# A change to a kernel

A Trainium2 kernel in raw Bass. Each change is traced through the code before it is run; then its result is given, and at the end why.

## The inputs

From the reference program:

~~~python
kernel_name = 'mk_gnn_resnorm_d2_gnn_r32_2d070c'
~~~

The reference program's inputs, by name, type and shape:

~~~text
x: float32 [3125, 64]
src: int32 [53125]
dst: int32 [53125]
edge_attr_3: float32 [53125, 3]
edge_attr_64: float32 [53125, 64]
L0_gnn_W: float32 [8, 64, 64]
L0_gnn_root: float32 [64, 64]
L0_gnn_gamma: float32 [64]
L0_gnn_beta: float32 [64]
L1_gnn_W1: float32 [64, 128]
L1_gnn_b1: float32 [128]
L1_gnn_W2: float32 [128, 64]
L1_gnn_b2: float32 [64]
L1_gnn_bn_gamma: float32 [64]
L1_gnn_bn_beta: float32 [64]
~~~

## The kernel

This version passes the check below. Parts that the changes do not touch are left out, as marked.

~~~python
import math
from contextlib import ExitStack
import concourse.bass as bass
from concourse import mybir
F32 = mybir.dt.float32
I32 = mybir.dt.int32
I16 = mybir.dt.int16
U8 = mybir.dt.uint8
F8 = mybir.dt.float8e4
BF16 = mybir.dt.bfloat16
ALU = mybir.AluOpType
ACT = mybir.ActivationFunctionType
AX = mybir.AxisListType
def gnn_two_layers(nc, x, src, dst, ea3, ea64, wk_d, root_d, gamma0, beta0,
                   w1_d, b1_d, w2_d, b2_d, gamma1, beta1, out):
    P = 128
    N, C = x.shape
    E = src.shape[0]
    NK = wk_d.shape[0]
    HID = w1_d.shape[1]
    D = ea3.shape[1]
    SLOTS = 4
    CH = 8
    T = -(-E // (P * CH * SLOTS)) * CH * SLOTS
    NCH = T // CH
    AHEAD = SLOTS
    STEP = 2
    IDXS = STEP * CH
    GATHERED = CH // 2 * 16
    LEAD_TRIPS = 4
    WIN = 12
    KIN = NK + 1
    ZW = KIN * WIN
    RW = CH * WIN
    NR = -(-(N + WIN) // RW)
    NPAD = NR * RW
    PN = 125
    EVEN = PN // 16 * 16
    NT = N // PN
    TPB = 7
    NB = -(-NT // TPB)
    NQ = -(-NT // 4)
    FULL = E // P
    REST = E - FULL * P
    BLK = -(-T // P)
    LASTROWS = FULL - (BLK - 1) * P
    TB = T - (BLK - 1) * P
    GROUP = 2
    GWIN = 20
    PAIRS = NT * GWIN
    G = T // GROUP
    GPC = CH // GROUP
    NA = -(-(N + GWIN) // 4) * 4
    MB = 2
    KEPT = 2 * MB
    TPA = 4
    AB = TPA * PN
    NAB = -(-N // AB)
    SPLIT = 3
    OVER_AT = 3
    WARM = 12
    TPP = 2 * TPA
    HIGH_BITS = -0x0F0F0F10
    COUNT_SCALE = 512.0
    NOWHERE = -8192.0
    MAGIC = 12582912.0
    EPS = 1e-5
# ... lines 68 to 71 left out
    with ctx:
        def sb(name, shape, dt=F32):
            return ctx.enter_context(nc.sbuf_tensor(name, shape, dt))
        def sem(name):
            return ctx.enter_context(nc.semaphore(name))
# ... lines 77 to 118 left out
        zero = sb("zero", [P, 1])
        ident = sb("ident", [P, P])
        ones = sb("ones", [P, P])
        iota_i = pair[:, 0, 0:2, :].rearrange("p t w -> p (t w)").bitcast(I32)
# ... lines 123 to 164 left out
        table = basis[0:PN, :, :].rearrange("p t k -> p (t k)").bitcast(BF16)[:, 0:NT * SPLIT * C].rearrange(
            "p (t c) -> p t c", c=SPLIT * C)
        h_c = basis[:, :, :].rearrange("p t k -> p (t k)")[:, 0:NB * AB].rearrange("p (q n) -> p q n", q=NB)
        x1_dram = nc.dram_tensor("x1_scratch", (N, C), F32).ap()
        ps = ctx.enter_context(nc.psum_tensor("ps", [P, 8, 512], F32))
# ... lines 170 to 227 left out
        hc_ready, stats_ready, moments_ready, terms_ready = (
            sem("hc_ready"), sem("stats_ready"), sem("moments_ready"), sem("terms_ready"))
# ... lines 230 to 234 left out
        hid_ps_ready, hid_ready, h1_ps_ready = sem("hid_ps_ready"), sem("hid_ready"), sem("h1_ps_ready")
# ... lines 236 to 238 left out
        block = ctx.enter_context(nc.Block())
        def upper_halves(a):
            lead = [slice(None)] * (len(a.shape) - 1)
            return a.bitcast(BF16)[(*lead, slice(1, None, 2))]
        def node_major(a):
            return a.rearrange("(t p) c -> p t c", p=PN)
        def bank_tiles(layer, b):
            if layer == 0:
                return range(max(0, NT - (NB - b) * TPB), NT - (NB - 1 - b) * TPB)
            return range(b * TPP, min((b + 1) * TPP, NT))
        def tiles_of(a, layer, b):
            ts = bank_tiles(layer, b)
            return a[:, ts[0]:ts[-1] + 1, :]
        def nodes_of(v, layer, b):
            ts = bank_tiles(layer, b)
            return v[:, ts[0]:ts[-1] + 1]
        def halves_of(q):
            return [max(0, min(AB, N - (2 * q + half) * AB)) for half in range(2)]
        def partitions_of(q):
            return P if halves_of(q)[1] else C
        nodes_by_half = [sum(halves_of(q)[half] for q in range(NB)) for half in range(2)]
        JOIN = math.sqrt(nodes_by_half[0] * nodes_by_half[1]) / N
        def hid_bank(b):
            return (7, 0)[b % 2]
        def turned_bank(q):
            return (5, 6, 0, 1)[q]
        def by_channel(q):
            return h_c[0:partitions_of(q), q, 0:halves_of(q)[0]]
        ea64_full = ea64[0:FULL * P, :].rearrange("(t p) c -> p t c", p=P)
        adj8 = adj[:, :, :].bitcast(F8)
        @block.sync
        def _(sp):
            sp.wait_ge(pads_set, 3)
            def load_rows(tile, d, loaded, per):
                lead = (BLK - 1) * P * P
                view = d if per == 1 else d.rearrange("e d -> (e d)")
                sp.dma_start(tile[:, 0:BLK - 1], view[0:lead * per].rearrange(
                    "(b r k) -> r b k", b=BLK - 1, r=P)).then_inc(loaded, 16)
                sp.dma_start(tile[0:LASTROWS, BLK - 1], view[lead * per:FULL * P * per].rearrange(
                    "(r k) -> r k", r=LASTROWS)).then_inc(loaded, 16)
                sp.dma_start(tile[LASTROWS:LASTROWS + 1, BLK - 1, 0:REST * per],
                             view[FULL * P * per:E * per].rearrange("(r k) -> r k", r=1)).then_inc(loaded, 16)
# ... lines 281 to 297 left out
            def load_ea(c, s):
                sp.wait_ge(z_done, c * 2 + 2)
                sp.dma_start(rows[:, s, :, C:P], ea64_full[:, bass.ds(c * CH, CH), :]).then_inc(ea_loaded[s], 16)
# ... lines 301 to 329 left out
        def _(pool):
            nc.gpsimd.memset(ident[:, :], 0.0).then_inc(pool_step, 1)
            nc.gpsimd.iota(iota_i[:, :], pattern=[[1, PAIRS]], base=0, channel_multiplier=0).then_inc(iota_ready, 1)
            pool.wait_ge(pool_step, 1)
            nc.gpsimd.affine_select(out=ident[:, :], in_=ident[:, :], compare_op=ALU.not_equal, fill=1.0,
                                    base=0, pattern=[[-1, P]], channel_multiplier=1).then_inc(ident_ready, 1)
            def gather_chunk(i, s, in_step):
# ... lines 337 to 355 left out
            with nc.Fori(LEAD_TRIPS, NCH // SLOTS, engines=[pool.engine], head_slot={pool.engine: 0}) as i:
                for s in range(SLOTS):
                    gather_chunk(i, s, in_step=True)
            def gather_again(of, layer):
                with pool.Fori(0, T) as t:
                    pool.wait_ge(fb_idx_ready[layer], t + 1)
                    pool.wait_ge(fb_added[layer], t * NR + 1)
                    pool.sem_inc(begun, 1)
                    pool.indirect_dma_start(
                        rows[:, 0, 0, 0:C], None, of,
                        bass.IndirectOffsetOnAxis(ap=fb_idx[:, 0:1], axis=0)).then_inc(fb_fetched[layer], 16)
            pool.wait_ge(flag_ready, 1)
            flag = pool.value_load(missed_any[0:1, 0:1], min_val=0, max_val=1 << 30)
            with pool.If(flag > 0):
                pool.wait_ge(agg_done, 1)
                gather_again(x, 0)
            pool.wait_ge(over_flag_ready, 1)
            flag1 = pool.value_load(missed_any[0:1, 1:2], min_val=0, max_val=1 << 30)
            with pool.If(flag1 > 0):
                pool.wait_ge(x1_stored, 16)
                gather_again(x1_dram, 1)
        @block.tensor
        def _(pe):
            pe.wait_ge(ident_ready, 1)
            def turn_rows(dstp, rows_of, turned):
                for b in range(BLK):
                    n = P if b < BLK - 1 else TB
                    last = nc.tensor.transpose(dstp[:, b * P:b * P + n], rows_of(b)[0:n, :], ident[0:n, 0:n])
                last.then_inc(turned, 1)
            pe.wait_ge(src_f_ready, 1)
            turn_rows(ps[:, 4, :], lambda b: src_rows_f[:, b, :], src_turned)
            pe.wait_ge(dst_f_ready, 1)
            turn_rows(ps[:, 5, :], lambda b: dst_rows_f[:, b, :], dst_turned)
            pe.wait_ge(ones_ready, 1)
            pe.wait_ge(src_col_ready, 1)
            pe.wait_ge(base_ready, 1)
            nc.tensor.matmul(ps[:, 6, 0:T], ones[0:1, :], base_f[0:1, 0:T], start=True, stop=True)
            nc.tensor.matmul(ps[:, 4, 0:T], ones[0:1, :], base_f[0:1, 1:T + 1],
                             start=True, stop=True).then_inc(base_spread, 1)
            pe.wait_ge(ea3_loaded, 48)
            for d in range(D):
                turn_rows(ps[:, (0, 1, 7)[d], :], lambda b: ea3_rows[:, b, :, d], ea3_turned)
            def turn_x():
                nc.tensor.transpose(xt_ps, x_now[:, :], ident[0:PN, 0:PN]).then_inc(xt_turned, 1)
            def through_root(j):
                pe.wait_ge(xt_ready, j + 1)
                nc.tensor.matmul(xroot_ps, xt[:, :], root[:, :], start=True, stop=True).then_inc(xroot_done, 1)
            ALL = slice(0, CH)
            def count_pairs(c, g, n, par=0):
                t = g * GROUP + n
                if n == 0:
                    if t % (CH // 2) == 0:
                        pe.wait_ge(oh_ready, c * 2 + (t // (CH // 2) + 1))
                    pe.wait_ge(adj_kept, c * GPC + (g + 1 + KEPT - MB))
                return nc.tensor.matmul(m_ps[0:PN, g % MB, 0:PAIRS], ohp[:, par, t, :], pair[:, par, t, :],
                                        start=(n == 0), stop=(n == GROUP - 1), skip_group_check=True)
            def carry_over(c, g, par):
                t = g * GROUP + GROUP - 1
                at = pe.value_load(bass.AP(turn, offset=c * GPC + g, ap=[[G, 1], [1, 1]]))
                nc.tensor.matmul(
                    m_ps[0:PN, (g + 1) % MB, 0:PAIRS].rearrange("p (j w) -> p j w", w=GWIN)[:, :, 0],
                    ohp[:, par, t, :],
                    bass.AP(pair, offset=at + (par * CH + t) * PAIRS, ap=[[2 * CH * PAIRS, P], [GWIN, NT]]),
                    start=False, stop=True, skip_group_check=True).then_inc(m_ready, 1)
            def sums_of(rows_of, par, first, ts):
                return t_ps[rows_of, par, first + ts.start * WIN:first + ts.stop * WIN]
            def sum_ea(par, z_of, ts=ALL):
                nc.tensor.matmul(sums_of(slice(C, P), par, RW, ts), ident[:, C:P], z_of[:, ts, NK, :],
                                 start=True, stop=True)
            def through_kernels(par, z_of, ready, ts=ALL):
                for k in range(NK):
                    low = C * (k % 2)
                    last = nc.tensor.matmul(sums_of(slice(low, low + C), par, 0, ts), wk[:, k, :], z_of[0:C, ts, k, :],
                                            start=(k < 2), stop=(k >= NK - 2))
                last.then_inc(ready, 1)
            def count_edges(par, hot_of, ts=ALL):
                return nc.tensor.matmul(sums_of(slice(0, C), par, RW, ts), upper_halves(ones[:, 0:C]),
                                        upper_halves(hot_of)[:, ts, NK * WIN:ZW], start=True, stop=True)
            pe.wait_ge(weights_loaded, 96)
            pe.wait_ge(t_ready, 2)
            count_pairs(0, 0, 0)
            count_pairs(0, 0, 1).then_inc(m_ready, 1)
            def chunk(i, s, first=False, turns=True):
                c, par = i * SLOTS + s, s % 2
                prev, two = 1 - par, i * (SLOTS // STEP) + s // STEP
                for t in range(CH):
                    g, n = t // GROUP, t % GROUP
                    if g + 1 < GPC:
                        count_pairs(c, g + 1, n, par)
                    else:
                        count_pairs(i * SLOTS + (s + 1), 0, n, prev)
                    if n == GROUP - 1:
                        carry_over(c, g, par)
                    half = t // (CH // 2)
                    if t == 0:
                        pe.wait_ge(ea_loaded[s], i * 16 + 16)
                        pe.wait_ge(whot_ready, c + 1)
                    if t % (CH // 2) == 0:
                        pe.wait_ge(gathered[s][half], i * GATHERED + GATHERED)
                        pe.wait_ge(zsb_ready, c * 2 + (half + 1))
                    at = (t % (CH // 2)) * ZW
                    last = nc.tensor.matmul(z_ps[:, half, at:at + ZW], rows[:, s, t, :], whot[:, par, t, :],
                                            start=True, stop=True)
                    if t % (CH // 2) == CH // 2 - 1:
                        last.then_inc(z_done, 1)
                    if t == CH // 2 - 1 and not first:
                        pe.wait_ge(zsb_ready, c * 2 + 2)
                        if par == 0:
                            pe.wait_ge(xroot_ready, two + 1)
                        else:
                            pe.wait_ge(xt_ready, two + 1)
                        sum_ea(prev, z_sb[:, prev, :, :, :])
                        through_kernels(prev, z_sb[:, prev, :, :, :], t_ready)
                if par == 0:
                    pe.wait_ge(x_copied, two + 1)
                pe.wait_ge(added, c * CH + CH)
                count_edges(par, whot[:, par, :, :]).then_inc(whot_used, 1)
                if turns:
                    if par == 0:
                        turn_x()
                    else:
                        through_root(two)
            def last_chunk(i, s):
                c = i * SLOTS + s
                z_of, hot_of = z_sb[:, 1, :, :, :], whot[:, 1, :, :]
                pe.wait_ge(ea_loaded[s], i * 16 + 16)
                pe.wait_ge(whot_ready, c + 1)
                for half in range(2):
                    ts = slice(half * CH // 2, (half + 1) * CH // 2)
                    if half == 0:
                        for g in range(1, 3):
                            for n in range(GROUP):
                                count_pairs(c, g, n, 1)
                            carry_over(c, g - 1, 1)
                    pe.wait_ge(gathered[s][half], i * GATHERED + GATHERED)
                    pe.wait_ge(zsb_ready, c * 2 + (half + 1))
                    for t in range(ts.start, ts.stop):
                        at = (t - ts.start) * ZW
                        last = nc.tensor.matmul(z_ps[:, half, at:at + ZW], rows[:, s, t, :], whot[:, 1, t, :],
                                                start=True, stop=True)
                    last.then_inc(z_done, 1)
                    if half == 0:
                        for n in range(GROUP):
                            count_pairs(c, 3, n, 1)
                        carry_over(c, 2, 1)
                        pe.wait_ge(zsb_ready, c * 2 + 2)
                        sum_ea(0, z_sb[:, 0, :, :, :])
                        through_kernels(0, z_sb[:, 0, :, :, :], t_ready)
                        pe.wait_ge(added, c * CH + CH)
                    else:
                        pe.wait_ge(added, c * CH + 2 * CH)
                    count_edges(1 - half, hot_of, ts)
                    pe.wait_ge(zsb_ready, c * 2 + (half + 3))
                    sum_ea(1 - half, z_of, ts)
                    through_kernels(1 - half, z_of, t_ready, ts)
            for s in range(SLOTS):
                chunk(0, s, first=(s == 0))
                if s == 1:
                    pe.wait_ge(missed_ready, 1)
                    nc.tensor.matmul(ps[0:1, 7, 0:1], missed_row[:, 0:1], ones[:, 0:1],
                                     start=True, stop=True).then_inc(missed_summed, 1)
            with pe.Fori(1, NCH // SLOTS - 1) as i:
                for s in range(SLOTS):
                    chunk(i, s)
            for s in range(SLOTS - 1):
                chunk(NCH // SLOTS - 1, s, turns=(s < STEP))
            last_chunk(NCH // SLOTS - 1, SLOTS - 1)
            pe.wait_ge(flag_ready, 1)
            flag = pe.value_load(missed_any[0:1, 0:1], min_val=0, max_val=1 << 30)
            with pe.If(flag > 0):
                pe.wait_ge(agg_done, 1)
                with pe.Fori(0, T) as t:
                    with pe.Fori(0, NR) as r:
                        n = t * NR + r
                        pe.wait_ge(fb_fetched[0], t * 16 + 16)
                        pe.wait_ge(fb_ea, t * 16 + 16)
                        pe.wait_ge(fb_w[0], n + 1)
                        for half in range(2):
                            last = nc.tensor.matmul(
                                z_ps[:, half, 0:CH // 2 * ZW], rows[:, 0, 0, :],
                                fb_whot[:, half * (CH // 2):(half + 1) * (CH // 2), :, :].rearrange(
                                    "p w k n -> p (w k n)"), start=True, stop=True)
                        last.then_inc(fb_z, 1)
                        pe.wait_ge(fb_zsb, n + 1)
                        count_edges(0, fb_whot[:, :, :, :].rearrange("p w k n -> p w (k n)"))
                        sum_ea(0, z_sb[:, 0, :, :, :])
                        through_kernels(0, z_sb[:, 0, :, :, :], fb_t[0])
            pe.wait_ge(agg_done, 2)
            pe.wait_ge(fold_ready, 1)
            for b in range(NB):
                ts = bank_tiles(0, b)
                for j in ts:
                    last = nc.tensor.matmul(ps[0:PN, b, (j - ts[0]) * C:(j - ts[0] + 1) * C],
                                            agg[:, 0, j * PN:(j + 1) * PN], fold[:, :], start=True, stop=True)
                last.then_inc(folded, 1)
                if b == 1:
                    pe.wait_ge(counts_loaded, 16)
                    nc.tensor.transpose(ps[0:PN, 7, 0:NT], cnt_rows[:, :], ident[0:NT, 0:NT]).then_inc(counts_turned, 1)
            for n, (wait, ready) in enumerate(((h_summed[0], sums_ready[0]), (sq_summed[0], vars_ready[0]))):
                for b in range(NB):
                    pe.wait_ge(wait, b + 1)
                    last = nc.tensor.matmul(ps[0:PN, 6 + n, 0:C], ones[0:PN, 0:PN], bank_sums[:, n, b, :],
                                            start=(b == 0), stop=(b == NB - 1))
                last.then_inc(ready, 1)
            def adj_part(b, j):
                return adj8[0:PN, j, b * AB:min((b + 1) * AB, N)]
            def sum_part(b, low):
                return ps[low:low + C, b, 0:min(AB, N - b * AB)]
            pe.wait_ge(relu_added, 1)
            for _ in range(WARM):
                nc.tensor.matmul(ps[0:PN, 7, 0:AB], upper_halves(ident[0:PN, 0:PN]), adj8[0:PN, 0, 0:AB],
                                 start=True, stop=True)
            for tb in range(NB):
                pe.wait_ge(mid_ready, tb + 1)
                for j in bank_tiles(0, tb):
                    for b in range(NAB):
                        nc.tensor.matmul(ps[:, b, 0:min(AB, N - b * AB)], table[:, j, 0:P], adj_part(b, j),
                                         start=(j == 0), stop=False, skip_group_check=True)
            pe.wait_ge(lo_ready, NB)
            for b in range(NAB):
                for j in range(NT):
                    last = nc.tensor.matmul(sum_part(b, C * (j % 2)), table[:, j, P:P + C], adj_part(b, j),
                                            start=False, stop=(j >= NT - 2), skip_group_check=True)
                last.then_inc(adj_summed, 1)
                if b == OVER_AT:
                    pe.wait_ge(over_ready, 1)
                    nc.tensor.matmul(ps[0:1, 7, 0:1], missed_row[:, 0:1], ones[:, 0:1], start=True, stop=False)
                    nc.tensor.matmul(ps[0:1, 7, 0:1], over_row[:, 0:1], ones[0:PN, 0:1],
                                     start=False, stop=True).then_inc(over_summed, 1)
            pe.wait_ge(over_flag_ready, 1)
            flag1 = pe.value_load(missed_any[0:1, 1:2], min_val=0, max_val=1 << 30)
            with pe.If(flag1 > 0):
                with pe.Fori(0, T) as t:
                    with pe.Fori(0, NR) as r:
                        n = t * NR + r
                        pe.wait_ge(fb_fetched[1], t * 16 + 16)
                        pe.wait_ge(fb_w[1], n + 1)
                        nc.tensor.matmul(ps[C:P, 7, 0:RW], rows[:, 0, 0, 0:C], fb_hot[:, :],
                                         start=True, stop=True).then_inc(fb_t[1], 1)
            def through_w1(b):
                n = min(AB, N - b * AB)
                pe.wait_ge(u_act_ready, b + 1)
                pe.wait_ge(u_dve_ready, b + 1)
                if b >= 2:
                    pe.wait_ge(hid_ready, b - 1)
                nc.tensor.matmul(ps[:, hid_bank(b), 0:n], w1[:, :], u[:, b * AB:b * AB + n],
                                 start=True, stop=True).then_inc(hid_ps_ready, 1)
            def through_w2(b):
                n, low = min(AB, N - b * AB), C * (b % 2)
                pe.wait_ge(hid_ready, b + 1)
                nc.tensor.matmul(ps[low:low + C, 1 + b // 2, 0:n], w2[:, :], hid[:, b * AB:b * AB + n],
                                 start=True, stop=True).then_inc(h1_ps_ready, 1)
            for b in range(NAB):
                through_w1(b)
                if b >= 2 and b % 2 == 0:
                    through_w2(b - 2)
                    through_w2(b - 1)
            through_w2(NAB - 1)
            pe.wait_ge(terms_ready, 2)
            for half in range(2):
                last = nc.tensor.matmul(ps[C * half:C * (half + 1), 7, 0:3], fold[:, :], terms[:, :],
                                        start=True, stop=True)
            last.then_inc(joined, 1)
            pe.wait_ge(centring_ready, 4)
            for q in range(NB):
                if q % 2 == 0:
                    pe.wait_ge(scaled_dve, q // 2 + 1)
                else:
                    pe.wait_ge(scaled_act, q // 2 + 1)
                n = partitions_of(q)
                for i in range(halves_of(q)[0] // PN):
                    last = nc.tensor.matmul(ps[0:PN, turned_bank(q), i * P:i * P + n],
                                            h_c[0:n, q, i * PN:(i + 1) * PN], centring[0:n, 0:n],
                                            start=True, stop=True)
                last.then_inc(y_turned, 1)
        @block.scalar
        def _(act):
            with nc.allow_non_contiguous_dma(reason="the first chunk's list of indices"):
                act.dma_start(idx[:, 0:CH], src[0:CH * P].rearrange("(t p) -> p t", p=P)).then_inc(idx_loaded, 16)
            act.wait_ge(zero_ready, 1)
            nc.scalar.copy(agg[:, :, :].rearrange("p a n -> p (a n)"), zero[:, :].to_broadcast([P, 2 * NPAD])
                           ).then_inc(agg_cleared, 1)
            def lay_out(first, to, n=IDXS):
                nc.scalar.copy(bass.AP(idx, offset=to, ap=[[AHEAD * CH, P], [1, n]]),
                               src_col[:, bass.ds(first, n)]).then_inc(idx_ready, 1)
            act.wait_ge(src_col_ready, 1)
            lay_out(CH, CH, CH)
            for n in range(1, AHEAD // STEP):
                lay_out(n * IDXS, n * IDXS)
            act.wait_ge(base_kept, 1)
            def copy_x(i):
                nc.scalar.copy(x_now[:, :], x_nm[:, bass.ds(i, 1), :].rearrange("p t c -> p (t c)")).then_inc(x_copied, 1)
            def keep_x(i):
                act.wait_ge(xt_turned, i + 1)
                nc.scalar.copy(xt[:, :], xt_ps).then_inc(xt_ready, 1)
                copy_x(i + 1)
            act.wait_ge(x_loaded, 16)
            act.wait_ge(xpad_set, 1)
            copy_x(0)
            def keep_xroot(i):
                act.wait_ge(xroot_done, i + 1)
                nc.scalar.copy(xroot[:, bass.ds(i, 1), :].rearrange("p t c -> p (t c)"), xroot_ps
                               ).then_inc(xroot_ready, 1)
            def keep_pairs(c, g):
                start = act.value_load(bass.AP(base, offset=c * CH + g * GROUP, ap=[[T, 1], [1, 1]]))
                act.wait_ge(m_ready, c * GPC + (g + 1))
                act.wait_ge(adj_kept, c * GPC + (g + KEPT))
                nc.scalar.copy(bass.AP(adj, offset=start, ap=[[NT * NA, PN], [NA, NT], [1, GWIN]]),
                               m_ps[0:PN, g % MB, 0:PAIRS].rearrange("p (j w) -> p j w", w=GWIN)
                               ).then_inc(adj_kept, 1)
            def keep_z(c, par, half):
                if half == 0:
                    act.wait_ge(t_ready, c + 1)
                act.wait_ge(z_done, c * 2 + (2 * SLOTS + half + 1))
                n = CH // 2
                nc.scalar.copy(z_sb[:, par, half * n:(half + 1) * n, :, :],
                               z_ps[:, half, 0:n * ZW].rearrange("p (w k n) -> p w k n", w=n, k=KIN)
                               ).then_inc(zsb_ready, 1)
            def two_chunks(i, first=False, final=False):
                for par in range(STEP):
                    c = i * STEP + par
                    for g in range(GPC):
                        keep_pairs(c, g)
                        if g == 0 and not (first and par == 0):
                            keep_z(i * STEP + (par - 1), 1 - par, 1)
                        elif g == GPC // 2:
                            keep_z(c, par, 0)
                    if final:
                        continue
                    if par == 0:
                        keep_x(i)
                    else:
                        keep_xroot(i)
                if not final:
                    lay_out((i * STEP + AHEAD) * CH, (i & 1) * IDXS)
            two_chunks(0, first=True)
            with nc.Fori(1, NCH // STEP - 1, engines=[act.engine], head_slot={act.engine: 0}) as i:
                two_chunks(i)
            two_chunks(NCH // STEP - 1, final=True)
            keep_z(NCH - 1, 1, 1)
            def copy_fb_idx(layer):
                with act.Fori(0, T) as t:
                    act.wait_ge(fb_added[layer], t * NR + 1)
                    nc.scalar.copy(fb_idx[:, 0:1], src_col[:, bass.ds(t, 1)]).then_inc(fb_idx_ready[layer], 1)
                    if layer == 0:
                        with act.Fori(0, NR) as r:
                            n = t * NR + r
                            act.wait_ge(fb_z, n + 1)
                            for half in range(2):
                                m = CH // 2
                                last = nc.scalar.copy(
                                    z_sb[:, 0, half * m:(half + 1) * m, :, :],
                                    z_ps[:, half, 0:m * ZW].rearrange("p (w k n) -> p w k n", w=m, k=KIN))
                            last.then_inc(fb_zsb, 1)
            act.wait_ge(flag_ready, 1)
            flag = act.value_load(missed_any[0:1, 0:1], min_val=0, max_val=1 << 30)
            with act.If(flag > 0):
                act.wait_ge(agg_done, 1)
                copy_fb_idx(0)
            def batch_std():
                for b in range(NB):
                    act.wait_ge(centred[0], b + 1)
                    nc.scalar.activation(tiles_of(sq, 0, b), tiles_of(h, 0, b), ACT.Square).then_inc(squared[0], 1)
                act.wait_ge(vars_ready[0], 1)
                nc.scalar.activation(std[:, :], ps[0:PN, 7, 0:C], ACT.Sqrt, bias=eps[0:PN, 0:1], scale=1.0 / N
                                     ).then_inc(std_ready[0], 1)
            def square(layer, b):
                act.wait_ge(ln_centred[layer], b + 1)
                nc.scalar.activation(tiles_of(sq, layer, b), tiles_of(h, layer, b), ACT.Square).then_inc(ln_squared[layer], 1)
            def node_std(layer, b):
                act.wait_ge(ln_sq_summed[layer], b + 1)
                nc.scalar.activation(nodes_of(ln_std, layer, b), nodes_of(ln_sq_sum, layer, b), ACT.Sqrt,
                                     bias=eps[0:PN, 0:1], scale=1.0 / C).then_inc(ln_std_ready[layer], 1)
            batch_std()
            for b in range(NB):
                act.wait_ge(y_ready[0], b + 1)
                nc.scalar.activation(tiles_of(sq, 0, b), tiles_of(h, 0, b), ACT.Exp).then_inc(exp_ready, 1)
            nc.scalar.activation(unused[:, :], eps[0:PN, :], ACT.Sqrt)
            for k in range(NB + 1):
                b, c = k, k - 1
                if 0 <= c:
                    node_std(0, c)
                    act.wait_ge(x1_ready, c + 1)
                    nc.scalar.copy(tiles_of(table, 0, c)[:, :, 0:C], tiles_of(x1, 0, c)).then_inc(hi_ready, 1)
                    act.wait_ge(hi_left, c + 1)
                    nc.scalar.copy(tiles_of(table, 0, c)[:, :, C:2 * C], tiles_of(sq, 0, c)).then_inc(mid_ready, 1)
                if b < NB:
                    square(0, b)
            act.wait_ge(over_flag_ready, 1)
            flag1 = act.value_load(missed_any[0:1, 1:2], min_val=0, max_val=1 << 30)
            with act.If(flag1 > 0):
                act.wait_ge(x1_ready, NB)
                act.dma_start(node_major(x1_dram), x1[:, :, :]).then_inc(x1_stored, 16)
                copy_fb_idx(1)
                act.wait_ge(fb_done, 1)
            for b in range(NAB):
                n = min(AB, N - b * AB)
                act.wait_ge(adj_summed, b + 1)
                nc.scalar.activation(u[0:C, b * AB:b * AB + n], ps[0:C, b, 0:n], ACT.Copy,
                                     scale=COUNT_SCALE).then_inc(u_act_ready, 1)
            def keep_h(q):
                act.wait_ge(h1_ps_ready, min(2 * q + 2, NAB))
                nc.scalar.activation(by_channel(q), ps[0:partitions_of(q), 1 + q, 0:halves_of(q)[0]], ACT.Identity,
                                     bias=cols[0:partitions_of(q), 0:1]).then_inc(hc_ready, 1)
            act.wait_ge(cols_loaded, 96)
            for b in range(NAB):
                n = min(AB, N - b * AB)
                act.wait_ge(hid_ps_ready, b + 1)
                nc.scalar.activation(hid[:, b * AB:b * AB + n], ps[:, hid_bank(b), 0:n], ACT.Relu,
                                     bias=b1[:, 0:1]).then_inc(hid_ready, 1)
                if b >= 3 and b % 2 == 1:
                    keep_h(b // 2 - 1)
            for q in range(NAB // 2 - 1, NB):
                keep_h(q)
            act.wait_ge(joined, 1)
            act.wait_ge(var_ready, 1)
            nc.scalar.activation(std_c[:, :], ps[:, 7, 1:2], ACT.Sqrt, bias=var_eps[:, 0:1]).then_inc(std_c_ready, 1)
            act.wait_ge(shift_ready, 1)
            for q in range(1, NB, 2):
                nc.scalar.activation(by_channel(q), by_channel(q), ACT.Identity, scale=scale_c[0:partitions_of(q), 0:1],
                                     bias=shift_c[0:partitions_of(q), 0:1]).then_inc(scaled_act, 1)
            for k in range(NB + 1):
                if k >= 1:
                    node_std(1, k - 1)
                if k < NB:
                    square(1, k)
                if k >= 1 and len(bank_tiles(1, k - 1)) > TPA:
                    act.wait_ge(ln_rstd_ready[1], k)
                    for j in bank_tiles(1, k - 1)[TPA:]:
                        last = nc.scalar.activation(res[:, j, :], h[:, j, :], ACT.Copy, scale=ln_rstd[:, j:j + 1])
                    last.then_inc(out_act_ready, 1)
        @block.vector
        def _(dve):
            steps = [0]
            def then_wait(instruction):
                steps[0] += 1
                instruction.then_inc(dve_step, 1)
                dve.wait_ge(dve_step, steps[0])
            nc.vector.memset(zero[:, :], 0.0).then_inc(zero_ready, 1)
            nc.vector.memset(src_rows[0:TB, BLK - 1, :], 0).then_inc(pads_set, 1)
            nc.vector.memset(dst_rows[0:TB, BLK - 1, :], int(NOWHERE)).then_inc(pads_set, 1)
            nc.vector.memset(ea3_rows[0:TB, BLK - 1, :, :], 0.0).then_inc(pads_set, 1)
            nc.vector.memset(ones[:, :], 1.0).then_inc(ones_ready, 1)
            nc.vector.memset(eps[:, :], EPS).then_inc(eps_ready, 1)
            nc.vector.memset(base_f[0:1, T:T + 1], float(N))
            nc.vector.memset(fb_rel[:, :], 0.0).then_inc(z_done, 2 * SLOTS)
            nc.vector.memset(x_nm[:, NT:NT + 2, :], 0.0).then_inc(xpad_set, 1)
            dve.wait_ge(src_loaded, 48)
            nc.vector.tensor_copy(src_rows_f[:, 0:BLK - 1, :], src_rows[:, 0:BLK - 1, :])
            nc.vector.tensor_copy(src_rows_f[0:TB, BLK - 1, :], src_rows[0:TB, BLK - 1, :]).then_inc(src_f_ready, 1)
            dve.wait_ge(dst_loaded, 48)
            nc.vector.tensor_copy(dst_rows_f[:, 0:BLK - 1, :], dst_rows[:, 0:BLK - 1, :])
            nc.vector.tensor_copy(dst_rows_f[0:TB, BLK - 1, :], dst_rows[0:TB, BLK - 1, :]).then_inc(dst_f_ready, 1)
            dve.wait_ge(src_turned, 1)
            nc.vector.tensor_copy(src_col[:, T:T + AHEAD * CH], ps[:, 4, 0:AHEAD * CH])
            nc.vector.tensor_copy(srcf[:, :], ps[:, 4, 0:T])
            nc.vector.tensor_copy(src_col[:, 0:T], ps[:, 4, 0:T]).then_inc(src_col_ready, 1)
            dve.wait_ge(dst_turned, 1)
            nc.vector.tensor_copy(base_f[0:1, 0:T], ps[0:1, 5, 0:T]).then_inc(base_ready, 1)
            nc.vector.tensor_copy(base[0:1, 0:T], ps[0:1, 5, 0:T]).then_inc(base_kept, 1)
            nc.vector.tensor_copy(dst_col[:, :], ps[:, 5, 0:T]).then_inc(dst_col_ready, 1)
            nc.vector.memset(basis[:, :, NK], 1.0)
            nc.vector.memset(basis[:, T:T + STEP * CH, 0:NK], 0.0)
            nc.vector.memset(comb[:, T:T + STEP * CH], -1.0)
# ... lines 820 to 858 left out
            def each(v, n):
                return v.rearrange("p (t a) -> p t a", a=1).to_broadcast([P, v.shape[-1], n])
            def build_weights(c, par):
                dve.wait_ge(whot_ready, c)
                nc.vector.tensor_tensor(hot[:, :, :], iota_p.rearrange("p (a w) -> p a w", a=1).to_broadcast([P, CH, WIN]), each(rel[:, bass.ds(c * CH, CH)], WIN), ALU.is_equal
                                        ).then_inc(hot_ready, 1)
                dve.wait_ge(whot_used, c)
                dve.wait_ge(hot_ready, c + 1)
                nc.vector.tensor_tensor(
                    whot[:, par, :, :].rearrange("p t (k w) -> p t k w", k=KIN),
                    hot[:, :, :].rearrange("p t (a w) -> p t a w", a=1).to_broadcast([P, CH, KIN, WIN]),
                    basis[:, bass.ds(c * CH, CH), :].rearrange("p t (k a) -> p t k a", a=1
                                                               ).to_broadcast([P, CH, KIN, WIN]),
                    ALU.mult).then_inc(whot_ready, 1)
            def build_pairs(c, par, half):
                n = CH // 2
                for t in range(half * n, (half + 1) * n):
                    nc.vector.tensor_scalar(pair[:, par, t, :], iota_h[:, :], comb[:, bass.ds(c * CH + t, 1)], None,
                                            ALU.is_equal)
                for t in range(half * n, (half + 1) * n):
                    last = nc.vector.tensor_scalar(ohp[:, par, t, :], iota_h[:, 0:PN], srcp[:, bass.ds(c * CH + t, 1)],
                                                   None, ALU.is_equal)
                last.then_inc(oh_ready, 1)
            def starts_of(c, ts):
                return [dve.value_load(bass.AP(base, offset=c * CH + t, ap=[[T, 1], [1, 1]])) for t in ts]
            def add_windows(c, par, at, ts=range(CH), later=0):
                dve.wait_ge(t_ready, c + (3 + later))
                for t in ts:
                    view = bass.AP(agg, offset=at[t], ap=[[2 * NPAD, P], [NPAD, 2], [1, WIN]])
                    dve.wait_ge(added, c * CH + (t + 2 * CH))
                    nc.vector.tensor_tensor(
                        view, view, t_ps[:, par, 0:2 * RW].rearrange("p (a w) -> p a w", a=2)[:, :, t * WIN:(t + 1) * WIN],
                        ALU.add).then_inc(added, 1)
# ... lines 892 to 920 left out
            def two_chunks(i, first=False):
                for par in range(STEP):
# ... lines 923 to 933 left out
                    build_weights(after, par)
            two_chunks(0, first=True)
            dve.wait_ge(missed_summed, 1)
            nc.vector.tensor_copy(missed_any[0:1, 0:1], ps[0:1, 7, 0:1]).then_inc(flag_ready, 1)
            with nc.Fori(1, NCH // STEP - 1, engines=[dve.engine], head_slot={dve.engine: 0}) as i:
                two_chunks(i)
            add_windows(NCH - 3, 1, starts_of(NCH - 3, range(CH)))
            nc.vector.tensor_tensor(fold[:, :], ident[:, 0:C], ident[:, C:P], ALU.add).then_inc(fold_ready, 1)
            at, ends_at = starts_of(NCH - 2, range(CH)), starts_of(NCH - 1, range(CH))
            add_windows(NCH - 2, 0, at)
# ... lines 944 to 980 left out
            def spread(v, layer, b):
                return v.rearrange("p (a c) -> p a c", a=1).to_broadcast([PN, len(bank_tiles(layer, b)), C])
            def per_node(v, layer, b):
                return nodes_of(v, layer, b).rearrange("p (t a) -> p t a", a=1).to_broadcast(
                    [PN, len(bank_tiles(layer, b)), C])
            def from_bank(bank, layer, b):
                return ps[0:PN, bank, 0:len(bank_tiles(layer, b)) * C].rearrange("p (t c) -> p t c", c=C)
            def sum_tiles(of, n, layer, b, done):
                nc.vector.tensor_reduce(bank_sums[:, n, b, :], tiles_of(of, layer, b).rearrange("p t c -> p c t"),
                                        AX.X, ALU.add).then_inc(done, 1)
            def batch_scale(gamma):
                dve.wait_ge(sums_ready[0], 1)
                for b in range(NB):
                    nc.vector.scalar_tensor_tensor(out=tiles_of(h, 0, b), in0=spread(ps[0:PN, 6, 0:C], 0, b),
                                                   scalar=-1.0 / N, in1=tiles_of(h, 0, b), op0=ALU.mult, op1=ALU.add
                                                   ).then_inc(centred[0], 1)
                for b in range(NB):
                    dve.wait_ge(squared[0], b + 1)
                    sum_tiles(sq, 1, 0, b, sq_summed[0])
                dve.wait_ge(std_ready[0], 1)
                then_wait(nc.vector.reciprocal(std[:, :], std[:, :]))
                then_wait(nc.vector.tensor_tensor(scale[:, :], std[:, :], gamma, ALU.mult))
            def scale_and_add(layer, b, added_to_it):
                nc.vector.tensor_tensor(tiles_of(h, layer, b), tiles_of(h, layer, b), spread(scale[:, :], layer, b),
                                        ALU.mult).then_inc(scaled[layer], 1)
                dve.wait_ge(scaled[layer], b + 1)
                nc.vector.tensor_tensor(tiles_of(h, layer, b), tiles_of(h, layer, b), added_to_it,
                                        ALU.add).then_inc(y_ready[layer], 1)
            def centre_nodes(layer, b):
                nc.vector.tensor_reduce(nodes_of(ln_sum, layer, b), tiles_of(h, layer, b), AX.X, ALU.add
                                        ).then_inc(ln_summed[layer], 1)
                dve.wait_ge(ln_summed[layer], b + 1)
                nc.vector.scalar_tensor_tensor(out=tiles_of(h, layer, b), in0=per_node(ln_sum, layer, b),
                                               scalar=-1.0 / C, in1=tiles_of(h, layer, b), op0=ALU.mult, op1=ALU.add
                                               ).then_inc(ln_centred[layer], 1)
            def sum_node_squares(layer, b):
                dve.wait_ge(ln_squared[layer], b + 1)
                nc.vector.tensor_reduce(nodes_of(ln_sq_sum, layer, b), tiles_of(sq, layer, b), AX.X, ALU.add
                                        ).then_inc(ln_sq_summed[layer], 1)
            def scale_nodes(layer, b, to, ready):
                dve.wait_ge(ln_std_ready[layer], b + 1)
                nc.vector.reciprocal(nodes_of(ln_rstd, layer, b), nodes_of(ln_std, layer, b)).then_inc(ln_rstd_ready[layer], 1)
                dve.wait_ge(ln_rstd_ready[layer], b + 1)
                nc.vector.tensor_tensor(tiles_of(to, layer, b), tiles_of(h, layer, b), per_node(ln_rstd, layer, b),
                                        ALU.mult).then_inc(ready, 1)
# ... lines 1026 to 1078 left out
            dve.wait_ge(centring_ready, 3)
            nc.vector.tensor_tensor(centring[:, :], centring[:, :], ident[:, :], ALU.add).then_inc(centring_ready, 1)
            for half, nodes in enumerate(nodes_by_half):
                low = C * half
# ... lines 1083 to 1102 left out
            for b in range(NAB):
                n = min(AB, N - b * AB)
                dve.wait_ge(adj_summed, b + 1)
                nc.vector.scalar_tensor_tensor(out=u[C:P, b * AB:b * AB + n], in0=ps[C:P, b, 0:n],
                                               scalar=COUNT_SCALE, in1=agg[C:P, 1, b * AB:b * AB + n],
                                               op0=ALU.mult, op1=ALU.add).then_inc(u_dve_ready, 1)
                if b < NB:
# ... lines 1110 to 1143 left out
            def add_x1(q):
                ts = bank_tiles(1, q)
                dve.wait_ge(y_turned, q + 1)
                if len(ts) == TPP:
                    def by_half(v):
                        return tiles_of(v, 1, q).rearrange("p (a i) c -> p a i c", a=2)
                    nc.vector.tensor_tensor(
                        by_half(h), ps[0:PN, turned_bank(q), 0:TPP * C].rearrange("p (i a c) -> p a i c", a=2, c=C),
                        by_half(x_nm), ALU.add).then_inc(ln_centred[1], 1)
                else:
                    nc.vector.tensor_tensor(h[:, ts[0], :], ps[0:PN, turned_bank(q), 0:C], x_nm[:, ts[0], :], ALU.add
                                            ).then_inc(ln_centred[1], 1)
# ... lines 1156 to 1170 left out
_INS = ["x", "src", "dst", "edge_attr_3", "edge_attr_64", "L0_gnn_W", "L0_gnn_root", "L0_gnn_gamma",
        "L0_gnn_beta", "L1_gnn_W1", "L1_gnn_b1", "L1_gnn_W2", "L1_gnn_b2", "L1_gnn_bn_gamma", "L1_gnn_bn_beta"]
def kernel(**inputs):
# ... lines 1174 to 1178 left out
    for name in _INS:
        a = np.ascontiguousarray(inputs[name])
        arrays[f"in_{name}"] = a
        args.append(nc.dram_tensor(f"in_{name}", a.shape, mybir.dt.from_np(a.dtype), kind="ExternalInput").ap())
    out = nc.dram_tensor("out", inputs["x"].shape, F32, kind="ExternalOutput").ap()
# ... lines 1184 to 1187 left out
~~~

## The check

Each version is built for the chip and then run in the instruction-level simulator with its race detector on. The run must end, and the outputs must be finite and agree with the reference within bounds. A version can fail by a data race, a semaphore race, a deadlock, NaN or inf, wrong values, a read of memory that it has not written, or a refusal by the build. The simulator fills memory that was never written with NaN and refuses most reads of bytes that still belong to an earlier tile.

## Change 1, to the kernel above

~~~diff
--- before.py
+++ after.py
@@ -561,10 +561,12 @@
                 return adj8[0:PN, j, b * AB:min((b + 1) * AB, N)]
             def sum_part(b, low):
                 return ps[low:low + C, b, 0:min(AB, N - b * AB)]
+            def unread(bank=4):
+                nc.tensor.matmul(ps[0:PN, bank, 0:AB], upper_halves(ident[0:PN, 0:PN]), adj8[0:PN, 0, 0:AB],
+                                 start=True, stop=True)
             pe.wait_ge(relu_added, 1)
             for _ in range(WARM):
-                nc.tensor.matmul(ps[0:PN, 7, 0:AB], upper_halves(ident[0:PN, 0:PN]), adj8[0:PN, 0, 0:AB],
-                                 start=True, stop=True)
+                unread(7)
             for tb in range(NB):
                 pe.wait_ge(mid_ready, tb + 1)
                 for j in bank_tiles(0, tb):
@@ -611,11 +613,15 @@
                     through_w2(b - 2)
                     through_w2(b - 1)
             through_w2(NAB - 1)
+            for _ in range(WARM):
+                unread()
             pe.wait_ge(terms_ready, 2)
             for half in range(2):
                 last = nc.tensor.matmul(ps[C * half:C * (half + 1), 7, 0:3], fold[:, :], terms[:, :],
                                         start=True, stop=True)
             last.then_inc(joined, 1)
+            for _ in range(WARM // 2):
+                unread()
             pe.wait_ge(centring_ready, 4)
             for q in range(NB):
                 if q % 2 == 0:
~~~

### Trace

1. Hunks in order.
 - Hunk 1 adds the helper `unread(bank=4)`, one matmul into `ps[0:PN, bank, 0:AB]` from `ident` and `adj8`. The warming loop before the layer-1 sums now calls `unread(7)`.
 - Hunk 2, first part: after `through_w2(NAB - 1)` and before `pe.wait_ge(terms_ready, 2)`, 12 calls to `unread()` write bank 4, partitions 0-124, columns 0-499.
 - Hunk 2, second part: after `last.then_inc(joined, 1)`, 6 more calls write bank 4. No semaphore is added or moved.

2. Sizes. `turned_bank` lists four banks, so NB is at most 4. The else branch of `add_x1` takes only `ts[0]`, so a short last group holds one tile. With TPP = 8 and PN = 125, that fits NT = 25, N = 3125: NB = ceil(25/7) = 4, and layer 1's groups are 8, 8, 8, 1. AB = 500 and NAB = ceil(3125/500) = 7. The four-entry bank list agrees.

3. Hunk 1. Does `unread(7)` differ from the removed matmul? With bank = 7 the output is `ps[0:PN, 7, 0:AB]`, and operands, flags and loop count are unchanged. The same instructions are issued 12 times; nothing changes here.

4. Operands of the new calls. The stationary operand is 125 x 125 bf16 halves of `ident`, the moving one 125 x 500 fp8 of `adj8`, and the output is 500 fp32 = 2000 bytes, within a 2048-byte bank. The same form already runs before the sums, so it is a legal matmul. Whether the left-out declarations let another buffer share `adj`'s bytes by this time is not visible.

5. Earlier users of bank 4. The layer-1 sums fill banks 0 to 6. The u copies read bank 4 at b = 4 on ScalarE and VectorE. `through_w1(4)` waits `u_act_ready` 5 and `u_dve_ready` 5 on the PE queue before the new calls, so those reads have finished.

6. Later users of bank 4. `through_w2(b)` writes `ps[low:low + C, 1 + b // 2, 0:n]`.
 - b = 0: bank 1, partitions 0-63.
 - b = 3: bank 2, partitions 64-127.
 - b = 6, the last: bank 1 + 3 = 4, low = 0, n = 3125 - 3000 = 125, then `.then_inc(h1_ps_ready, 1)` takes the count to 7.
 So bank 4 holds the second linear layer's result for the last 125 nodes immediately before the first group of `unread()`.

7. Who reads that result? On ScalarE, `keep_h(q)` waits `h1_ps_ready, min(2 * q + 2, NAB)` and copies `ps[0:partitions_of(q), 1 + q, 0:halves_of(q)[0]]`. For q = 3 the wait is min(8, 7) = 7, the bank is 4, `halves_of(3)` is [125, 0], and 64 partitions are read. The trailing loop `range(NAB // 2 - 1, NB)` = 2, 3 does call it.

8. Is there any wait on PE between `through_w2(6)` and the first `unread()`? The printed lines have none: the added loop follows `through_w2(NAB - 1)` directly, and `pe.wait_ge(terms_ready, 2)` comes after it. `hc_ready`, which `keep_h` raises, is not waited for on PE. The last waits PE passed are `hid_ready` 7 and the u waits, all earlier than `keep_h(3)`: the relu of b = 6 raises `hid_ready` to 7, and only then does ScalarE reach `keep_h(2)` and `keep_h(3)`.

9. Overlap. The write covers partitions 0-124, columns 0-499 of bank 4; the read covers partitions 0-63, columns 0-124 of it. The read starts only once `h1_ps_ready` is 7, which is when PE proceeds into the 12 writes. They are unordered on the same bytes. The Trainium skill's PSUM page says a TensorE write and a ScalarE read on one bank and quadrant at the same time raise a collision error. The matmul also overwrites h1, so values would be wrong as well.

10. Second group. It follows `terms_ready` 2; the lines that raise this are left out, so whether `keep_h(3)` is finished by then does not show. The turned banks are 5, 6, 0, 1, not 4, so no later printed result is lost there.

11. Weighing. No wait of PE is changed, so a hang has no source, and semaphore counts are untouched. The fault met first is the unordered write of bank 4 against `keep_h(3)`; the wrong values come only at the output comparison. The forecast is a data race between the first `unread()` loop and ScalarE's read of bank 4.

Verdict before the run: it fails with a data race (chance of passing: 3 in 100).

### Result

The version failed with a data race.

~~~text
PsumBankConflict: PSUM bank conflict (core 0): Activation READ(ps) and the earlier PE WRITE(ps) both use PSUM bank 4, partitions 0-31, and nothing orders them: the earlier instruction is PE instruction #2066 and engine Activation is only synchronized with PE instructions through #2054.
Prior Instruction I-2437 :  PE Matmult out=[dt.float32@ps_set+2048:[[4096, 125], [1, 500]]] in=[dt.float8e4@adj_set:[[78700, 125], [1, 500]], dt.bfloat16@ident_set+1:[[256, 125], [2, 125]]] start_tensor_calc=True stop_tensor_calc=True tile_size=(128, 128) tile_position=(0, 0) 
Current Instruction I-2994 : ACT Activation wait:S[h1_ps_ready]>=7 out=[dt.float32@basis_set+1500:[[3888, 64], [1, 125]]] in=[dt.float32@ps_set+2048:[[4096, 64], [1, 125]], dt.float32@cols_set:[[3, 64], [1, 1]], 1, 0] func=ActivationFunctionType.Identity  update:S[hc_ready]++1
~~~

## Trying a fix

Steps 6 to 9 found this fault: the Matmult I-2437 is `unread()` on bank 4, and I-2994 is `keep_h(3)` with `h1_ps_ready` 7. The repair can supply a bank without pending readers; bank 5 serves both added loops without delaying them.

~~~diff
--- before.py
+++ after.py
@@ -562,5 +562,5 @@
             def sum_part(b, low):
                 return ps[low:low + C, b, 0:min(AB, N - b * AB)]
-            def unread(bank=4):
+            def unread(bank=5):
                 nc.tensor.matmul(ps[0:PN, bank, 0:AB], upper_halves(ident[0:PN, 0:PN]), adj8[0:PN, 0, 0:AB],
                                  start=True, stop=True)
~~~

PE passed `u_act_ready` 6 and `u_dve_ready` 6 in `through_w1(5)`, so the printed reads of bank 5 are over. Its next printed use is `turned_bank(0)`, written later on the same queue and read only after `y_turned` 1. No count or space changes. The remaining risk is a left-out VectorE line that uses bank 5 or a buffer sharing the bytes of `adj`; that seems unlikely. Chance of passing: 86 in 100.

The patched version passed the check.

The run confirms that with `bank=5` the check finds no conflict; the patched version was not run on a chip. The patch cures the fault: both added loops and their counts stay, and no wait is added. A wait on PE for `hc_ready` at NB before the first added loop would also order these writes after `keep_h(3)`, but the loop would then no longer overlap `keep_h`; that repair was not run. The second loop's move was not tested alone. That left-out lines spare bank 5 was a guess, and the run raised no objection.

## Why change 1 failed

Deciding rule, from the Trainium skill's PSUM page: TensorE writing and ScalarE reading one bank and quadrant at once raises `PSUM_COLLISION`, and colliding reads mostly get wrong data. The code adds that the matmul overwrites the h1 values awaiting the copy. A chip would be harmed where the two overlap, or where the write comes first; not run there.

Before the change, the printed PE lines wrote nothing to bank 4 after `through_w2(NAB - 1)`: the join went to bank 7 and the turned results to banks 5, 6, 0 and 1, so `keep_h(3)` needed no wait on PE's side.

The trace in hindsight. The forecast was right. Steps 6 to 8 decided it.

The message agrees with N = 3125: 25 × 3148 = 78700, the row of `adj`.

One overstatement: step 9's "so values would be wrong as well" holds only if a write precedes or collides with the copy; a copy finished first keeps h1. The patched version lacks this second fault, since `unread()` no longer writes bank 4 there.

Step 4's doubt about bytes shared with `adj` rested on left-out declarations; the patched version keeps those operands and met no objection in the simulator. Step 10 left `terms_ready` open, and the result does not settle it, because the patch moved the second loop off bank 4 too.

To carry over. When dummy matmuls are added to keep TensorE busy, find the other engines' accesses to their PSUM bank and quadrants, above all the read of the last result written there, and check that something orders them before the dummy matmuls, or choose a bank where that already holds; the semaphore the producer raised releases the reader but does not hold TensorE back.
